# Rework of the fused two-layer kernel's last tiles (slots, output bank, work moved to VectorE), with the mixing-bias DMA and mixing-weight copies redistributed

A Trainium2 kernel in raw Bass, reviewed for correctness before it was run.

## The reference

~~~python
import numpy as np
import jax
import jax.numpy as jnp
def _softmax(x, axis=-1):
    return jax.nn.softmax(x, axis=axis)
def _gelu(x):
    return jax.nn.gelu(x, approximate=True)
def _silu(x):
    return jax.nn.silu(x)
def _sigmoid(x):
    return jax.nn.sigmoid(x)
def _layernorm(x, axis=-1, eps=1e-05):
    m = jnp.mean(x, axis=axis, keepdims=True)
    v = jnp.var(x, axis=axis, keepdims=True)
    return (x - m) / jnp.sqrt(v + eps)
def _scatter_add(tgt, idx, src, axis=0):
    return tgt.at[idx].add(src)
def _segment_sum(src, seg, n):
    return jax.ops.segment_sum(src, seg, n)
kernel_name = 'mk_adaln_ffn_d2_seqx_r8_1f5007'
def setup_inputs(seed: int=0):
    np.random.seed(seed)
    _w = jnp.asarray
    def _rec_inputs():
        import jax
        import jax.numpy as jnp
        _rk = jax.random.key(seed)
        x = -0.000125 + 0.9999 * jax.random.normal(jax.random.fold_in(_rk, 1), (64, 32, 512), jnp.float32)
        _lenS = 32 - jax.random.randint(jax.random.fold_in(_rk, 7), (64,), 0, max(1, 32 // 4) + 1, jnp.int32)
        _lenS2 = 32 - jax.random.randint(jax.random.fold_in(_rk, 8), (64,), 0, max(1, 32 // 4) + 1, jnp.int32)
        cond_128 = 0.0061147 + 1.02565 * jax.random.normal(jax.random.fold_in(_rk, 11), (64, 128), jnp.float32)
        fside_S_0 = -0.022604 + 0.987366 * jax.random.normal(jax.random.fold_in(_rk, 12), (32,), jnp.float32)
        return (x, cond_128, fside_S_0)
    x, cond_128, fside_S_0 = _rec_inputs()
    def _L0_cond_setup():
        import jax, jax.numpy as jnp
        import numpy as np
        from jax import lax
        N, C_IN, L = (32, 32, 512)
        C_OUT, K, GROUPS = (32, 9, 4)
        C_DIM, PAD, STRIDE = (128, 4, 1)
        key = jax.random.key(seed)
        k1, k2, k3, k4, k5 = jax.random.split(key, 5)
        x = jax.random.normal(k1, (N, C_IN, L), dtype=jnp.float32)
        c = jax.random.normal(k2, (N, C_DIM), dtype=jnp.float32)
        weight = jax.random.normal(k3, (C_OUT, C_IN // GROUPS, K), dtype=jnp.float32)
        c_weight = jax.random.normal(k4, (C_OUT, C_DIM), dtype=jnp.float32)
        bias = jax.random.normal(k5, (C_OUT,), dtype=jnp.float32)
        return {'x': x, 'c': c, 'weight': weight, 'c_weight': c_weight, 'bias': bias}
    _L0_cond_all = _L0_cond_setup()
    _L0_cond_in = {k: v for k, v in _L0_cond_all.items() if k in ('weight', 'c_weight')}
    del _L0_cond_all
    def _L0_ffn_setup():
        import jax, jax.numpy as jnp
        import numpy as np
        QMAX = 127.0
        key = jax.random.key(seed)
        k1, k2 = jax.random.split(key)
        input_act = jax.random.normal(k1, (4, 256, 512), dtype=jnp.float32)
        weight = jax.random.normal(k2, (512, 512), dtype=jnp.float32) * 0.02
        return {'input_act': input_act, 'weight': weight}
    _L0_ffn_all = _L0_ffn_setup()
    _L0_ffn_in = {k: v for k, v in _L0_ffn_all.items() if k in ('weight',)}
    del _L0_ffn_all
    def _L1_cond_setup():
        import jax, jax.numpy as jnp
        import numpy as np
        K = 8
        T = 1.0
        D_EMBD = 128
        IN_C = 32
        OUT_C = 32
        BS = 32
        H = 512
        HID = 128
        key = jax.random.key(seed)
        ks = jax.random.split(key, 10)
        s = lambda fan_in: 1.0 / np.sqrt(fan_in)
        return {'x': jax.random.normal(ks[0], (BS, IN_C, H), dtype=jnp.float32), 'embedding': jax.random.normal(ks[1], (BS, D_EMBD), dtype=jnp.float32), 'W0': jax.random.normal(ks[2], (D_EMBD, HID), dtype=jnp.float32) * s(D_EMBD), 'b0': jnp.zeros((HID,), dtype=jnp.float32), 'W1': jax.random.normal(ks[3], (HID, HID), dtype=jnp.float32) * s(HID), 'b1': jnp.zeros((HID,), dtype=jnp.float32), 'W2': jax.random.normal(ks[4], (HID, K), dtype=jnp.float32) * s(HID), 'b2': jnp.zeros((K,), dtype=jnp.float32), 'weight': jax.random.normal(ks[5], (K, OUT_C, IN_C, 1), dtype=jnp.float32) * s(IN_C), 'bias_k': jax.random.normal(ks[6], (K, OUT_C), dtype=jnp.float32) * 0.1}
    _L1_cond_all = _L1_cond_setup()
    _L1_cond_in = {k: v for k, v in _L1_cond_all.items() if k in ('W0', 'b0', 'W1', 'b1', 'W2', 'b2', 'weight', 'bias_k')}
    del _L1_cond_all
    def _L1_ffn_setup():
        import jax, jax.numpy as jnp
        import numpy as np
        import math
        IN_DIM = 512
        FEATURES = 512
        BATCH, SEQ = (8, 256)
        key = jax.random.key(seed)
        kx, kk = jax.random.split(key)
        x = jax.random.normal(kx, (BATCH, SEQ, IN_DIM), dtype=jnp.float32)
        kernel = jax.random.randint(kk, (IN_DIM, FEATURES), 0, 2) > 0
        scale = jnp.asarray(1.0 / math.sqrt(IN_DIM), dtype=jnp.float32)
        return {'x': x, 'kernel': kernel, 'scale': scale}
    _L1_ffn_all = _L1_ffn_setup()
    _L1_ffn_in = {k: v for k, v in _L1_ffn_all.items() if k in ('kernel', 'scale')}
    del _L1_ffn_all
    return {'x': x, 'cond_128': cond_128, 'fside_S_0': fside_S_0, 'L0_cond_weight': _L0_cond_in['weight'], 'L0_cond_c_weight': _L0_cond_in['c_weight'], 'L0_ffn_weight': _L0_ffn_in['weight'], 'L1_cond_W0': _L1_cond_in['W0'], 'L1_cond_b0': _L1_cond_in['b0'], 'L1_cond_W1': _L1_cond_in['W1'], 'L1_cond_b1': _L1_cond_in['b1'], 'L1_cond_W2': _L1_cond_in['W2'], 'L1_cond_b2': _L1_cond_in['b2'], 'L1_cond_weight': _L1_cond_in['weight'], 'L1_cond_bias_k': _L1_cond_in['bias_k'], 'L1_ffn_kernel': _L1_ffn_in['kernel'], 'L1_ffn_scale': _L1_ffn_in['scale']}
def reference(x, cond_128, fside_S_0, L0_cond_weight, L0_cond_c_weight, L0_ffn_weight, L1_cond_W0, L1_cond_b0, L1_cond_W1, L1_cond_b1, L1_cond_W2, L1_cond_b2, L1_cond_weight, L1_cond_bias_k, L1_ffn_kernel, L1_ffn_scale):
    import jax
    import jax.numpy as jnp
    def _L0_cond_ref(x, c, weight, c_weight, bias):
        import jax, jax.numpy as jnp
        import numpy as np
        from jax import lax
        N, C_IN, L = (32, 32, 512)
        C_OUT, K, GROUPS = (32, 9, 4)
        C_DIM, PAD, STRIDE = (128, 4, 1)
        out = lax.conv_general_dilated(x, weight, window_strides=(STRIDE,), padding=[(PAD, PAD)], dimension_numbers=('NCH', 'OIH', 'NCH'), feature_group_count=GROUPS)
        ctx = jnp.einsum('nd,od->no', c, c_weight)
        out = out + ctx[:, :, None] + bias[None, :, None]
        return out
    def _L0_ffn_ref(input_act, weight):
        import jax, jax.numpy as jnp
        import numpy as np
        QMAX = 127.0
        w_scale = jnp.max(jnp.abs(weight), axis=-1, keepdims=True) / QMAX
        w_q = jnp.round(weight / w_scale).astype(jnp.int8)
        a_scale = jnp.max(jnp.abs(input_act), axis=-1, keepdims=True) / QMAX
        x_q = jnp.round(input_act / a_scale).astype(jnp.int8)
        acc = jnp.matmul(x_q.astype(jnp.int32), w_q.T.astype(jnp.int32))
        scale = a_scale * w_scale.T[None, :, :]
        out = (acc.astype(jnp.float32) * scale).astype(jnp.float16)
        return out
    def _L1_cond_ref(x, embedding, W0, b0, W1, b1, W2, b2, weight, bias_k):
        import jax, jax.numpy as jnp
        import numpy as np
        K = 8
        T = 1.0
        D_EMBD = 128
        IN_C = 32
        OUT_C = 32
        BS = 32
        H = 512
        HID = 128
        h = jax.nn.gelu(embedding @ W0 + b0, approximate=False)
        h = jax.nn.gelu(h @ W1 + b1, approximate=False)
        att = jax.nn.softmax((h @ W2 + b2) / T, axis=-1)
        agg_w = jnp.einsum('bk,koi->boi', att, weight[..., 0])
        agg_b = att @ bias_k
        out = jnp.einsum('boi,bih->boh', agg_w, x) + agg_b[:, :, None]
        return out
    def _L1_ffn_ref(x, kernel, scale):
        import jax, jax.numpy as jnp
        import numpy as np
        import math
        IN_DIM = 512
        FEATURES = 512
        BATCH, SEQ = (8, 256)
        w = kernel.astype(x.dtype) * 2.0 - 1.0
        return scale * jnp.einsum('bsi,if->bsf', x, w)
    x = x + _L0_ffn_ref(_L0_cond_ref(x, cond_128, L0_cond_weight, L0_cond_c_weight, fside_S_0), L0_ffn_weight)
    x = x + _L1_ffn_ref(_L1_cond_ref(x, cond_128, L1_cond_W0, L1_cond_b0, L1_cond_W1, L1_cond_b1, L1_cond_W2, L1_cond_b2, L1_cond_weight, L1_cond_bias_k), L1_ffn_kernel, L1_ffn_scale)
    return x
_drawn_inputs = setup_inputs
def setup_inputs(seed=0):
    import zlib
    import numpy as np
    out = dict(_drawn_inputs(seed))
    spreads = {'L1_cond_b0': (0.0, 0.606), 'L1_cond_b1': (0.0, 0.417), 'L1_cond_b2': (0.0, 0.332)}
    factors = {'L1_cond_bias_k': 8.0}
    for name, (base, spread) in spreads.items():
        noise = np.random.default_rng([zlib.crc32(name.encode()), seed]).standard_normal(out[name].shape)
        drawn = base * np.exp(spread * noise) if base else spread * noise
        out[name] = jnp.asarray(drawn.astype(out[name].dtype))
    for name, factor in factors.items():
        out[name] = (out[name] * factor).astype(out[name].dtype)
    return out
~~~

## The kernel before

This version passed the check below.

~~~python
from contextlib import ExitStack
import concourse.bass as bass
from concourse import mybir
P = 128
F32 = mybir.dt.float32
F32R = mybir.dt.float32r
F16 = mybir.dt.float16
U8 = mybir.dt.uint8
ALU = mybir.AluOpType
ACT = mybir.ActivationFunctionType
AX_X = mybir.AxisListType.X
QMAX = 127.0
HALF_BIAS = 1536.0
ROUND = 1.5 * 2.0 ** 23 + 0x6600
TINY = 1.2e-38
def adaln_ffn(nc, x, cond, fside, conv_w, cond_w, ffn0_w, w0, b0, w1, b1, w2, b2, mix_w, mix_b,
              ffn1_w, ffn1_scale, out):
    B, C, L = x.shape
    D = cond.shape[1]
    _, CG, TAPS = conv_w.shape
    G = C // CG
    NK = w2.shape[1]
    NB = P // C
    NT = B // NB
    LC = L // P
    JS = 3
    MS = TAPS // JS
    PAD = TAPS // 2
    XW = L + JS * (MS - 1)
    KC = JS * C
    OL = P // C
    OH = C // OL
    NQ = B * C // 512
    WARM = (9, 3, 3)
    assert D == P and MS * JS == TAPS and KC + C == P and NT == 16 and OH * B <= 512 and NQ == 4
    x_rows = x.rearrange("b c l -> (b c) l")
    out_rows = out.rearrange("b c l -> (b c) l")
    with ExitStack() as ctx:
        def sb(name, shape, dt=F32):
            return ctx.enter_context(nc.sbuf_tensor(name, shape, dt))
        def sem(name):
            return ctx.enter_context(nc.semaphore(name))
        ident = sb("ident", [P, P])
        ident_h = sb("ident_h", [P, P], F16)
        ones = sb("ones", [P, P])
        ones_r = sb("ones_r", [2, P], F32R)
        half_col = sb("half_col", [P, 1])
        group_mask = sb("group_mask", [C, G])
        conv_raw = sb("conv_raw", [C, CG, TAPS])
        conv_spread = sb("conv_spread", [C, MS, JS, G, CG])
        conv_st = sb("conv_st", [P, MS - 1, C])
        conv_last = sb("conv_last", [P, 2, NB, C])
        bias_cb = sb("bias_cb", [P, B])
        fside_col = sb("fside_col", [P, 1])
        cond_raw = sb("cond_raw", [B, D])
        cond_w_raw = sb("cond_w_raw", [C, D])
        cond_T = sb("cond_T", [D, B + C])
        q_raw = sb("q_raw", [P, LC, L])
        q_round = sb("q_round", [P, LC, L])
        q_max = sb("q_max", [P, 3, LC])
        q_inv = sb("q_inv", [P, LC])
        wq = sb("wq", [P, LC, L], F16)
        w_scale = sb("w_scale", [P, L])
        w_diag = sb("w_diag", [P, LC, P])
        sign_raw = sb("sign_raw", [P, LC, L], U8)
        sign = sb("sign", [P, LC, L], F32R)
        scale_col = sb("scale_col", [P, 1])
        w0_sb = sb("w0_sb", [D, P])
        w1_sb = sb("w1_sb", [P, P])
        w2_sb = sb("w2_sb", [P, NK])
        b0_col = sb("b0_col", [P, 1])
        b1_col = sb("b1_col", [P, 1])
        b2_rows = sb("b2_rows", [B, NK])
        mixk = sb("mixk", [NK, C, C])
        mixb = sb("mixb", [NK, C])
        hid = sb("hid", [P, 2, B])
        att = sb("att", [B, 3, NK])
        att_s = sb("att_s", [B, 4])
        att_T = sb("att_T", [NK, B])
        aggb = sb("aggb", [B, 2, C], F32R)
        aggb_row = sb("aggb_row", [2, B * C], F32R)
        aggb_bc = sb("aggb_bc", [P, NT, P])
        mix = sb("mix", [P, NT, P])
        x3 = sb("x3", [P, 2, NB, XW])
        xr = sb("xr", [P, 2, L])
        row_max = sb("row_max", [P, 2])
        a_scale = sb("a_scale", [P, 2])
        a_floor = sb("a_floor", [P, 2])
        a_inv = sb("a_inv", [P, 2])
        rounded = sb("rounded", [P, 2, L])
        xq = sb("xq", [P, 2, LC, P], F16)
        delta = sb("delta", [P, 2, L], F16)
        x1 = sb("x1", [P, 3, L])
        z = sb("z", [P, 2, L])
        z_hi = sb("z_hi", [P, 2, L], F32R)
        z_lo = sb("z_lo", [P, 2, L], F32R)
        res = sb("res", [P, 2, L])
        ps = ctx.enter_context(nc.psum_tensor("ps", [P, 8, 512], F32))
        Y = [ps[:, 0, :], ps[:, 1, :]]
        TURN = [ps[:, 2, :], ps[:, 3, :]]
        ACC, FIN = ps[:, 4, :], ps[:, 6, :]
        Z = [ps[:, 5, :], ps[:, 7, :]]
        SMALL = Z[1]
        QTURN = [Z[0], FIN]
        BC = [FIN, Z[1]]
        warm_set = sem("warm_set"); pads_set = sem("pads_set"); quad_ones = [sem("quad_ones0"), sem("quad_ones1")]
        consts_set = sem("consts_set"); ident_part = sem("ident_part"); ident_ready = sem("ident_ready")
        ident_h_ready = sem("ident_h_ready"); mask_part = sem("mask_part"); mask_ready = sem("mask_ready")
        rows_zeroed = sem("rows_zeroed"); mix_zeroed = sem("mix_zeroed"); sign_ready = sem("sign_ready")
        cond_in = sem("cond_in"); conv_in = sem("conv_in"); fside_in = sem("fside_in")
        q_in = [sem("q_in0"), sem("q_in1")]; sign_in = sem("sign_in"); scale_in = sem("scale_in")
        w0_in = sem("w0_in"); mlp_in = sem("mlp_in"); mixk_in = sem("mixk_in")
        cond_turned = sem("cond_turned"); cond_copied = sem("cond_copied")
        spread_ready = sem("spread_ready"); conv_turned = sem("conv_turned"); conv_copied = sem("conv_copied")
        ctx_ready = sem("ctx_ready"); bias_copied = sem("bias_copied")
        h_mm = sem("h_mm"); h_ready = sem("h_ready")
        logits_mm = sem("logits_mm"); soft_step = sem("soft_step"); exp_ready = sem("exp_ready")
        att_ready = sem("att_ready"); att_turned = sem("att_turned"); att_copied = sem("att_copied")
        aggb_mm = sem("aggb_mm"); aggb_hi = sem("aggb_hi"); aggb_lo = sem("aggb_lo"); aggb_rows = sem("aggb_rows")
        agg_mm = sem("agg_mm"); agg_copied = sem("agg_copied"); bc_mm = sem("bc_mm"); bc_copied = sem("bc_copied")
        q_maxima = sem("q_maxima"); q_scales = sem("q_scales"); q_floored = sem("q_floored")
        q_inverted = sem("q_inverted"); q_rounded = sem("q_rounded"); q_turned = sem("q_turned")
        wq_ready = sem("wq_ready"); diag_ready = sem("diag_ready"); wsc_mm = sem("wsc_mm"); wsc_ready = sem("wsc_ready")
        x3_in = [sem("x3_in0"), sem("x3_in1")]
        xr_in = [sem("xr_in0"), sem("xr_in1")]
        stored = [sem("stored0"), sem("stored1")]
        bias_rows = sem("bias_rows"); conv_done = sem("conv_done"); max_done = sem("max_done")
        scale_part = sem("scale_part"); quant_done = sem("quant_done"); turn_done = sem("turn_done")
        xq_ready = sem("xq_ready"); ffn0_done = sem("ffn0_done"); delta_ready = sem("delta_ready")
        x1_ready = sem("x1_ready"); mix_done = sem("mix_done"); z_ready = sem("z_ready")
        hi_ready = sem("hi_ready"); lo_ready = sem("lo_ready"); ffn1_done = sem("ffn1_done")
        res_ready = sem("res_ready")
        def need(eng, s, value):
            if not isinstance(value, int) or value > 0:
                eng.wait_ge(s, value)
        def tile(k, off):
            return 2 * k + off, k + off // 2, off % 2
        def is_step(k, par, *numbers):
            return isinstance(k, int) and 2 * k + par in numbers
        def live(k, off):
            return not isinstance(k, int) or 0 <= 2 * k + off < NT
        def x1_slot(k, off):
            return x1[:, 2 if is_step(k, off, NT - 1) else off % 2, :]
        def steps(eng, lead, step, lags, last=NT):
            for i in range(2 * lead):
                step(i // 2, i % 2)
            with eng.Fori(lead, last // 2) as k:
                step(k, 0)
                step(k, 1)
            for i in range(last, NT + lags):
                step(i // 2, i % 2)
        def mix_block(b, ol):
            return mix[C * b:C * (b + 1), :, C * b + ol:C * (b + 1):OL]
        def agg_block(b, ol):
            return FIN[C * ol:C * (ol + 1), :].rearrange("p (o t b) -> p b t o", o=OH, b=NB)[:, b]
        block = ctx.enter_context(nc.Block())
        @block.sync
        def _(sp):
            sp.wait_ge(pads_set, 2)
            def step(k, par):
                if live(k, par):
                    t, half, s = tile(k, par)
                    need(sp, conv_done, t - 1)
                    for j in range(JS):
                        sp.dma_start(x3[C * j:C * j + C, s, :, PAD - j:PAD - j + L],
                                     x[bass.ds(NB * t, NB)].rearrange("b c l -> c b l")).then_inc(x3_in[s], 16)
                if live(k, par - 1):
                    t, half, s = tile(k, par - 1)
                    need(sp, x1_ready, t - 1)
                    sp.dma_start(xr[:, s, :], x_rows[bass.ds(P * t, P), :]).then_inc(xr_in[s], 16)
                if live(k, par - 5):
                    t, half, s = tile(k, par - 5)
                    sp.wait_ge(res_ready, t + 1)
                    sp.dma_start(out_rows[bass.ds(P * t, P), :], res[:, s, :]).then_inc(stored[s], 16)
            steps(sp, 3, step, 5)
            for s in range(2):
                sp.wait_ge(stored[s], 16 * (NT // 2))
        @block.tensor
        def _(pe):
            pe.wait_ge(warm_set, 1)
            for n in range(WARM[0]):
                pe.matmul(ACC[:, 0:P], ones[:], ones[:], start=True, stop=True)
            pe.wait_ge(ident_ready, 1)
            pe.wait_ge(cond_in, 32)
            pe.transpose(TURN[1][:, 0:B], cond_raw[:], ident[0:B, 0:B])
            pe.transpose(TURN[1][:, B:B + C], cond_w_raw[:], ident[0:C, 0:C]).then_inc(cond_turned, 1)
            pe.wait_ge(spread_ready, MS)
            for m in range(MS):
                mm = pe.transpose(TURN[0][0:KC, m * C:(m + 1) * C],
                                  conv_spread[:, m].rearrange("o j g c -> o (j g c)"), ident[0:C, 0:C])
            mm.then_inc(conv_turned, 1)
            for n in range(WARM[1]):
                pe.matmul(ACC[:, 0:P], ones[:], ones[:], start=True, stop=True)
            pe.wait_ge(cond_copied, 1)
            pe.matmul(SMALL[KC:P, 0:B], cond_T[:, B:B + C], cond_T[:, 0:B], start=True, stop=True).then_inc(ctx_ready, 1)
            for n in range(WARM[2]):
                pe.matmul(ACC[:, 0:P], ones[:], ones[:], start=True, stop=True)
            pe.wait_ge(conv_copied, 2)
            pe.wait_ge(rows_zeroed, 1)
            pe.wait_ge(quad_ones[0], 1)
            def hidden1():
                pe.wait_ge(w0_in, 32)
                pe.matmul(ACC[:, 0:B], w0_sb[:], cond_T[:, 0:B], start=True, stop=True).then_inc(h_mm, 1)
            def hidden2():
                pe.wait_ge(h_ready, 1)
                pe.wait_ge(mlp_in, 64)
                pe.wait_ge(bias_copied, 1)
                pe.matmul(SMALL[:, 0:B], w1_sb[:], hid[:, 0, :], start=True, stop=True).then_inc(h_mm, 1)
            def ffn0_weights(a):
                pe.wait_ge(q_rounded, a + 1)
                need(pe, wq_ready, a - 1)
                for c in range(LC):
                    mm = pe.transpose(QTURN[a % 2].bitcast(F16)[:, P * c:P * (c + 1)],
                                      q_round[:, a, :].bitcast(F16)[:, 2 * P * c:2 * P * (c + 1):2], ident_h[:])
                mm.then_inc(q_turned, 1)
            def ffn0_scales():
                pe.wait_ge(diag_ready, LC)
                for a in range(LC):
                    mm = pe.matmul(ACC[:, P * a:P * (a + 1)], ones[:], w_diag[:, a, :], start=True, stop=True)
                mm.then_inc(wsc_mm, 1)
            def logits():
                pe.wait_ge(h_ready, 2)
                pe.matmul(SMALL[0:B, B:B + NK], hid[:, 1, :], w2_sb[:], start=True, stop=True).then_inc(logits_mm, 1)
            def attention():
                pe.wait_ge(att_ready, 1)
                pe.transpose(SMALL[0:NK, 0:B], att[:, 2, :], ident[0:B, 0:B]).then_inc(att_turned, 1)
            def mixed_bias():
                pe.wait_ge(att_copied, 1)
                pe.wait_ge(mixk_in, 32)
                pe.matmul(SMALL[0:B, 2 * B:2 * B + C], att_T[:], mixb[:], start=True, stop=True).then_inc(aggb_mm, 1)
            def mixing_weights():
                for h in range(OH):
                    mm = pe.matmul(FIN[:, B * h:B * (h + 1)],
                                   mixk[:, OL * h:OL * (h + 1), :].rearrange("k o c -> k (o c)"), att_T[:],
                                   start=True, stop=True)
                mm.then_inc(agg_mm, 1)
            def spread_bias(n):
                need(pe, bc_copied, n)
                for q in (n, n + 1):
                    pe.matmul(BC[q % 2], ones_r[:], aggb_row[:, 512 * q:512 * (q + 1)], start=True, stop=True)\
                      .then_inc(bc_mm, 1)
            def conv_tile(k, off):
                t, half, s = tile(k, off)
                pe.wait_ge(x3_in[s], 16 * JS * (half + 1))
                pe.wait_ge(bias_rows, t + 1)
                need(pe, quant_done, t - 1)
                for m in range(MS):
                    for b in range(NB):
                        w = conv_st[:, m, :] if m < MS - 1 else conv_last[:, s, b, :]
                        mm = pe.matmul(Y[s][C * b:C * (b + 1), :], w, x3[:, s, b, JS * m:JS * m + L],
                                       start=(m == 0), stop=(m == MS - 1), tile_position=(0, C * b))
                mm.then_inc(conv_done, 1)
            def turn_tile(k, off):
                t, half, s = tile(k, off)
                pe.wait_ge(quant_done, t + 1)
                for c in range(LC):
                    mm = pe.transpose(TURN[s].bitcast(F16)[:, P * c:P * (c + 1)],
                                      rounded[:, s, :].bitcast(F16)[:, 2 * P * c:2 * P * (c + 1):2], ident_h[:])
                mm.then_inc(turn_done, 1)
            def ffn0_tile(k, off):
                t, half, s = tile(k, off)
                pe.wait_ge(xq_ready, t + 1)
                need(pe, delta_ready, t)
                for c in range(LC):
                    mm = pe.matmul(ACC, xq[:, s, c, :], wq[:, c, :], start=(c == 0), stop=(c == LC - 1))
                mm.then_inc(ffn0_done, 1)
            def mix_tile(k, off):
                t, half, s = tile(k, off)
                pe.wait_ge(x1_ready, t + 1)
                need(pe, z_ready, t - 1)
                for c in range(LC):
                    mm = pe.matmul(Z[s][:, P * c:P * (c + 1)], x1_slot(k, off)[:, P * c:P * (c + 1)], mix[:, t, :],
                                   start=True, stop=True)
                mm.then_inc(mix_done, 1)
            def ffn1_tile(k, off):
                t, half, s = tile(k, off)
                pe.wait_ge(hi_ready, t + 1)
                need(pe, res_ready, t)
                for c in range(LC):
                    pe.matmul(FIN, z_hi[:, s, P * c:P * (c + 1)], sign[:, c, :], start=(c == 0), stop=False)
                pe.wait_ge(lo_ready, t + 1)
                for c in range(LC):
                    mm = pe.matmul(FIN, z_lo[:, s, P * c:P * (c + 1)], sign[:, c, :], start=False, stop=(c == LC - 1))
                mm.then_inc(ffn1_done, 1)
            def step(k, par):
                if live(k, par) and not is_step(k, par, 1, 2, 3):
                    conv_tile(k, par)
                if is_step(k, par, 0):
                    hidden1()
                    pe.wait_ge(quad_ones[1], 1)
                    conv_tile(0, 1)
                    pe.wait_ge(ident_h_ready, 1)
                if is_step(k, par, 1):
                    hidden2()
                    ffn0_weights(0)
                    ffn0_weights(1)
                    ffn0_scales()
                    logits()
                    ffn0_weights(2)
                    ffn0_weights(3)
                    conv_tile(1, 0)
                    attention()
                    pe.wait_ge(wq_ready, LC)
                    pe.wait_ge(wsc_ready, 1)
                if is_step(k, par, 2):
                    mixed_bias()
                    mixing_weights()
                if is_step(k, par, 3):
                    spread_bias(2)
                if live(k, par - 1) and not is_step(k, par, NT):
                    ffn0_tile(k, par - 1)
                if is_step(k, par, 3):
                    pe.wait_ge(sign_ready, 1)
                    pe.wait_ge(bc_copied, NQ)
                if is_step(k, par, NT + 1):
                    mix_tile(k, par - 2)
                if live(k, par - 3):
                    ffn1_tile(k, par - 3)
                if live(k, par - 2) and not is_step(k, par, 2, NT, NT + 1):
                    mix_tile(k, par - 2)
                if live(k, par):
                    turn_tile(k, par)
                if is_step(k, par, 2):
                    conv_tile(1, 1)
                    pe.wait_ge(agg_copied, 2)
                    mix_tile(k, par - 2)
                    pe.wait_ge(aggb_rows, 32)
                    pe.wait_ge(consts_set, 2)
                    spread_bias(0)
                if is_step(k, par, NT - 1):
                    mix_tile(k, par - 1)
                    ffn0_tile(k, par)
            steps(pe, 2, step, 3, NT - 2)
        @block.vector
        def _(dve):
            for s in range(2):
                dve.memset(x3[0:KC, s, :, 0:PAD], 0.0)
                dve.memset(x3[0:KC, s, :, PAD - JS + 1 + L:XW], 0.0).then_inc(pads_set, 1)
            dve.memset(ones[:], 1.0).then_inc(warm_set, 1)
            dve.memset(ones_r[:].bitcast(F32), 1.0).then_inc(consts_set, 1)
            dve.memset(half_col[:], -HALF_BIAS).then_inc(consts_set, 1)
            dve.memset(x3[KC:P, 0], 1.0).then_inc(quad_ones[0], 1)
            dve.wait_ge(conv_in, 16)
            dve.wait_ge(mask_ready, 1)
            for m in range(MS):
                dve.tensor_tensor(conv_spread[:, m],
                                  conv_raw[:, :, JS * m:JS * (m + 1)].rearrange("o c j -> o j c").unsqueeze(2)
                                  .to_broadcast([C, JS, G, CG]),
                                  group_mask[:].unsqueeze(1).unsqueeze(3).to_broadcast([C, JS, G, CG]),
                                  ALU.mult).then_inc(spread_ready, 1)
            dve.wait_ge(cond_turned, 1)
            dve.tensor_copy(cond_T[:], TURN[1][:, 0:B + C]).then_inc(cond_copied, 1)
            dve.wait_ge(conv_turned, 1)
            dve.tensor_copy(conv_st[0:KC], TURN[0][0:KC, 0:(MS - 1) * C].rearrange("p (m o) -> p m o", m=MS - 1))\
               .then_inc(conv_copied, 1)
            dve.tensor_copy(conv_last[0:KC].rearrange("p s b o -> p (s b) o"),
                            TURN[0][0:KC, (MS - 1) * C:MS * C].unsqueeze(1).to_broadcast([KC, 2 * NB, C]))\
               .then_inc(conv_copied, 1)
            dve.wait_ge(ctx_ready, 1)
            dve.wait_ge(fside_in, 16)
            dve.tensor_scalar(bias_cb[KC:P, :], SMALL[KC:P, 0:B], fside_col[KC:P, 0:1], None, ALU.add)\
               .then_inc(bias_copied, 1)
            for a in range(LC):
                dve.wait_ge(q_in[a // 2], 16)
                dve.tensor_reduce(q_max[:, 0, a:a + 1], q_raw[:, a, :], AX_X, ALU.max, apply_absolute_value=True)\
                   .then_inc(q_maxima, 1)
            dve.wait_ge(q_maxima, LC)
            dve.tensor_scalar(q_max[:, 2, :], q_max[:, 0, :], 1.0 / QMAX, TINY, ALU.mult, ALU.max).then_inc(q_floored, 1)
            dve.tensor_scalar(q_max[:, 1, :], q_max[:, 0, :], 1.0 / QMAX, None, ALU.mult).then_inc(q_scales, 1)
            dve.wait_ge(q_floored, 1)
            dve.reciprocal(q_inv[:], q_max[:, 2, :]).then_inc(q_inverted, 1)
            def ffn0_weights():
                dve.wait_ge(q_inverted, 1)
                for a in range(LC):
                    dve.tensor_scalar(q_round[:, a, :], q_raw[:, a, :], q_inv[:, a:a + 1], ROUND, ALU.mult, ALU.add)\
                       .then_inc(q_rounded, 1)
            def ffn0_scales():
                dve.wait_ge(wsc_mm, 1)
                dve.tensor_copy(w_scale[:], ACC).then_inc(wsc_ready, 1)
            def softmax():
                dve.wait_ge(logits_mm, 1)
                dve.wait_ge(mlp_in, 64)
                dve.tensor_tensor(att[:, 0, :], SMALL[0:B, B:B + NK], b2_rows[:], ALU.add).then_inc(soft_step, 1)
                dve.wait_ge(soft_step, 1)
                dve.tensor_reduce(att_s[:, 0:1], att[:, 0, :], AX_X, ALU.max).then_inc(soft_step, 1)
                dve.wait_ge(soft_step, 2)
                dve.tensor_scalar(att_s[:, 1:2], att_s[:, 0:1], -1.0, None, ALU.mult).then_inc(soft_step, 1)
                dve.wait_ge(exp_ready, 1)
                dve.reciprocal(att_s[:, 3:4], att_s[:, 2:3]).then_inc(soft_step, 1)
                dve.wait_ge(soft_step, 4)
                dve.tensor_scalar(att[:, 2, :], att[:, 1, :], att_s[:, 3:4], None, ALU.mult).then_inc(att_ready, 1)
                dve.wait_ge(att_turned, 1)
                dve.tensor_copy(att_T[:], SMALL[0:NK, 0:B]).then_inc(att_copied, 1)
            def mixing_weights():
                dve.wait_ge(aggb_mm, 1)
                dve.tensor_copy(aggb[:, 0, :], SMALL[0:B, 2 * B:2 * B + C]).then_inc(aggb_hi, 1)
                dve.wait_ge(aggb_hi, 1)
                dve.tensor_tensor(aggb[:, 1, :], SMALL[0:B, 2 * B:2 * B + C], aggb[:, 0, :].bitcast(F32), ALU.subtract)\
                   .then_inc(aggb_lo, 1)
                dve.wait_ge(mix_zeroed, 1)
                dve.wait_ge(agg_mm, 1)
                for ol in range(OL // 2, OL):
                    for b in range(NB):
                        last = dve.tensor_copy(mix_block(b, ol), agg_block(b, ol))
                last.then_inc(agg_copied, 1)
            def quantise(k, off):
                t, half, s = tile(k, off)
                dve.wait_ge(conv_done, t + 1)
                dve.tensor_reduce(row_max[:, s:s + 1], Y[s], AX_X, ALU.max, apply_absolute_value=True)\
                   .then_inc(max_done, 1)
                dve.wait_ge(max_done, t + 1)
                dve.tensor_scalar(a_floor[:, s:s + 1], row_max[:, s:s + 1], 1.0 / QMAX, TINY, ALU.mult, ALU.max)\
                   .then_inc(scale_part, 1)
                dve.tensor_scalar(a_scale[:, s:s + 1], row_max[:, s:s + 1], 1.0 / QMAX, None, ALU.mult)\
                   .then_inc(scale_part, 1)
                dve.wait_ge(scale_part, 3 * t + 1)
                dve.reciprocal(a_inv[:, s:s + 1], a_floor[:, s:s + 1]).then_inc(scale_part, 1)
                need(dve, turn_done, t - 1)
                dve.wait_ge(scale_part, 3 * t + 3)
                dve.tensor_scalar(rounded[:, s, :], Y[s], a_inv[:, s:s + 1], ROUND, ALU.mult, ALU.add)\
                   .then_inc(quant_done, 1)
            def dequantise(k, off):
                t, half, s = tile(k, off)
                dve.wait_ge(ffn0_done, t + 1)
                need(dve, x1_ready, t - 1)
                dve.scalar_tensor_tensor(out=delta[:, s, :], in0=ACC, scalar=a_scale[:, s:s + 1],
                                         in1=w_scale[:], op0=ALU.mult, op1=ALU.mult).then_inc(delta_ready, 1)
            def result(k, off):
                t, half, s = tile(k, off)
                dve.wait_ge(ffn1_done, t + 1)
                need(dve, stored[s], 16 * half)
                dve.scalar_tensor_tensor(out=res[:, s, :], in0=FIN, scalar=scale_col[:, 0:1],
                                         in1=x1_slot(k, off), op0=ALU.mult, op1=ALU.add).then_inc(res_ready, 1)
            def mix_bias(k, off):
                t, half, s = tile(k, off)
                dve.wait_ge(mix_done, t + 1)
                need(dve, lo_ready, t - 1)
                dve.tensor_tensor(z[:, s, :].rearrange("p (c r) -> p c r", c=LC),
                                  Z[s].rearrange("p (c r) -> p c r", c=LC),
                                  aggb_bc[:, bass.ds(t, 1), :].to_broadcast([P, LC, P]), ALU.add).then_inc(z_ready, 1)
            def step(k, par):
                if live(k, par):
                    quantise(k, par)
                if is_step(k, par, 0):
                    ffn0_weights()
                if is_step(k, par, 1):
                    ffn0_scales()
                    softmax()
                if is_step(k, par, 2):
                    mixing_weights()
                if is_step(k, par, NT, NT + 1):
                    mix_bias(k, par - 2)
                if live(k, par - 1):
                    dequantise(k, par - 1)
                if is_step(k, par, 3):
                    dve.wait_ge(scale_in, 16)
                if live(k, par - 3):
                    result(k, par - 3)
                if is_step(k, par, 2):
                    dve.wait_ge(bc_copied, 1)
                if is_step(k, par, 3):
                    dve.wait_ge(bc_copied, NQ)
                if live(k, par - 2) and not is_step(k, par, NT, NT + 1):
                    mix_bias(k, par - 2)
            steps(dve, 2, step, 3)
        @block.scalar
        def _(act):
            act.dma_start(conv_raw[:], conv_w).then_inc(conv_in, 16)
            act.dma_start(cond_raw[:], cond).then_inc(cond_in, 16)
            act.dma_start(cond_w_raw[:], cond_w).then_inc(cond_in, 16)
            act.dma_start(fside_col[KC:P, :], fside.rearrange("(c a) -> c a", a=1)).then_inc(fside_in, 16)
            for h in range(2):
                act.dma_start(q_raw[:, 2 * h:2 * h + 2, :],
                              ffn0_w.rearrange("(a p) l -> p a l", p=P)[:, 2 * h:2 * h + 2, :]).then_inc(q_in[h], 16)
            act.dma_start(w1_sb[:], w1).then_inc(mlp_in, 16)
            act.dma_start(b1_col[:], b1.rearrange("(c a) -> c a", a=1)).then_inc(mlp_in, 16)
            act.dma_start(w2_sb[:], w2).then_inc(mlp_in, 16)
            act.dma_start(b2_rows[:], b2.partition_broadcast(B)).then_inc(mlp_in, 16)
            act.dma_start(mixk[:], mix_w).then_inc(mixk_in, 16)
            act.dma_start(mixb[:], mix_b).then_inc(mixk_in, 16)
            act.dma_start(sign_raw[:], ffn1_w.rearrange("(a p) f -> p a f", p=P)).then_inc(sign_in, 16)
            act.dma_start(scale_col[:], ffn1_scale.partition_broadcast(P)).then_inc(scale_in, 16)
            act.wait_ge(consts_set, 2)
            def hidden(n, product, bias_col):
                act.wait_ge(h_mm, n + 1)
                act.activation(hid[:, n, :], product, ACT.Gelu, bias=bias_col).then_inc(h_ready, 1)
            def ffn0_weights():
                for a in range(LC):
                    act.wait_ge(q_turned, a + 1)
                    act.activation(wq[:, :, P * a:P * (a + 1)],
                                   QTURN[a % 2].bitcast(F16)[:, 0:L].rearrange("p (c f) -> p c f", c=LC),
                                   ACT.Identity, bias=half_col[:, 0:1]).then_inc(wq_ready, 1)
            def exponentials():
                act.wait_ge(soft_step, 3)
                act.activation(att[:, 1, :], att[:, 0, :], ACT.Exp, bias=att_s[:, 1:2],
                               accum_out=att_s[:, 2:3]).then_inc(exp_ready, 1)
            def mixing_weights():
                act.wait_ge(aggb_lo, 1)
                for h in range(2):
                    act.dma_start(aggb_row[h:h + 1, :].bitcast(F32).rearrange("a (b o) -> a b o", b=B),
                                  aggb[:, h, :].bitcast(F32)).then_inc(aggb_rows, 16)
                act.wait_ge(mix_zeroed, 1)
                act.wait_ge(agg_mm, 1)
                for ol in range(OL // 2):
                    for b in range(NB):
                        last = act.activation(mix_block(b, ol), agg_block(b, ol), ACT.Copy)
                last.then_inc(agg_copied, 1)
            def spread_bias(n):
                for q in (n, n + 1):
                    act.wait_ge(bc_mm, q + 1)
                    act.activation(aggb_bc[:, NT // NQ * q:NT // NQ * (q + 1), :].rearrange("p t r -> p (t r)"),
                                   BC[q % 2], ACT.Copy).then_inc(bc_copied, 1)
            def high_part(k, off):
                t, half, s = tile(k, off)
                act.wait_ge(z_ready, t + 1)
                need(act, ffn1_done, t - 1)
                act.activation(z_hi[:, s, :], z[:, s, :], ACT.Copy).then_inc(hi_ready, 1)
            def quantised(k, off):
                t, half, s = tile(k, off)
                act.wait_ge(turn_done, t + 1)
                need(act, ffn0_done, t - 1)
                act.activation(xq[:, s].rearrange("p c r -> p (c r)"), TURN[s].bitcast(F16)[:, 0:L],
                               ACT.Identity, bias=half_col[:, 0:1]).then_inc(xq_ready, 1)
            def step(k, par):
                if is_step(k, par, 0):
                    act.wait_ge(w0_in, 32)
                    hidden(0, ACC[:, 0:B], b0_col[:, 0:1])
                if is_step(k, par, 1):
                    act.wait_ge(mlp_in, 64)
                    hidden(1, SMALL[:, 0:B], b1_col[:, 0:1])
                    ffn0_weights()
                    exponentials()
                if is_step(k, par, 2):
                    mixing_weights()
                if is_step(k, par, 3):
                    spread_bias(2)
                if live(k, par - 2) and not is_step(k, par, 2):
                    high_part(k, par - 2)
                if live(k, par):
                    quantised(k, par)
                if is_step(k, par, 2):
                    spread_bias(0)
                    high_part(k, par - 2)
            steps(act, 2, step, 3)
        @block.gpsimd
        def _(pool):
            nc.gpsimd.memset(ident[:], 0.0).then_inc(ident_part, 1)
            pool.wait_ge(ident_part, 1)
            nc.gpsimd.affine_select(out=ident[:], in_=ident[:], compare_op=ALU.not_equal, fill=1.0, base=0,
                                    pattern=[[-1, P]], channel_multiplier=1).then_inc(ident_ready, 1)
            pool.wait_ge(ident_ready, 1)
            nc.gpsimd.memset(group_mask[:], 1.0).then_inc(mask_part, 1)
            pool.wait_ge(mask_part, 1)
            nc.gpsimd.affine_select(out=group_mask[:], in_=group_mask[:], compare_op=ALU.is_ge, fill=0.0, base=0,
                                    pattern=[[-CG, G]], channel_multiplier=1).then_inc(mask_part, 1)
            pool.wait_ge(mask_part, 2)
            nc.gpsimd.affine_select(out=group_mask[:], in_=group_mask[:], compare_op=ALU.is_ge, fill=0.0,
                                    base=CG - 1, pattern=[[CG, G]], channel_multiplier=-1).then_inc(mask_ready, 1)
            pool.wait_ge(mask_ready, 1)
            nc.gpsimd.memset(conv_st[KC:P], 0.0).then_inc(rows_zeroed, 1)
            pool.wait_ge(rows_zeroed, 1)
            pool.dma_start(w0_sb[:], w0).then_inc(w0_in, 16)
            pool.dma_start(b0_col[:], b0.rearrange("(c a) -> c a", a=1)).then_inc(w0_in, 16)
            nc.gpsimd.tensor_copy(ident_h[:], ident[:]).then_inc(ident_h_ready, 1)
            pool.wait_ge(ident_h_ready, 1)
            nc.gpsimd.memset(x3[KC:P, 1], 1.0).then_inc(quad_ones[1], 1)
            pool.wait_ge(quad_ones[1], 1)
            def layer0_weights():
                pool.wait_ge(bias_rows, 2)
                nc.gpsimd.memset(mix[:], 0.0).then_inc(mix_zeroed, 1)
                pool.wait_ge(mix_zeroed, 1)
                pool.wait_ge(q_scales, 1)
                for a in range(LC):
                    nc.gpsimd.tensor_scalar(w_diag[:, a, :], ident[:], q_max[:, 1, a:a + 1], None, ALU.mult)\
                      .then_inc(diag_ready, 1)
                pool.wait_ge(diag_ready, LC)
            def layer1_weights():
                pool.wait_ge(x1_ready, 2)
                pool.wait_ge(sign_in, 16)
                nc.gpsimd.tensor_scalar(sign[:], sign_raw[:], 2.0, -1.0, ALU.mult, ALU.add).then_inc(sign_ready, 1)
                pool.wait_ge(sign_ready, 1)
            def step(k, par):
                if live(k, par):
                    t, half, s = tile(k, par)
                    if is_step(k, par, 0):
                        pool.wait_ge(bias_copied, 1)
                    need(pool, conv_done, t - 1)
                    need(pool, x1_ready, t - 2)
                    need(pool, lo_ready, t - 3)
                    nc.gpsimd.tensor_tensor(conv_last[KC:P, s],
                                            bias_cb[KC:P, bass.ds(NB * t, NB)].unsqueeze(2).to_broadcast([C, NB, C]),
                                            ident[KC:P, KC:P].unsqueeze(1).to_broadcast([C, NB, C]), ALU.mult)\
                              .then_inc(bias_rows, 1)
                if is_step(k, par, 1):
                    layer0_weights()
                if live(k, par - 2):
                    t, half, s = tile(k, par - 2)
                    pool.wait_ge(delta_ready, t + 1)
                    pool.wait_ge(xr_in[s], 16 * (half + 1))
                    if not is_step(k, par - 2, NT - 1):
                        need(pool, res_ready, t - 1)
                    pool.wait_ge(bias_rows, min(t + 3, NT) if isinstance(t, int) else t + 3)
                    nc.gpsimd.tensor_tensor(x1_slot(k, par - 2), xr[:, s, :], delta[:, s, :], ALU.add)\
                              .then_inc(x1_ready, 1)
                if is_step(k, par, 3):
                    layer1_weights()
                if live(k, par - 3):
                    t, half, s = tile(k, par - 3)
                    pool.wait_ge(hi_ready, t + 1)
                    nc.gpsimd.tensor_tensor(z_lo[:, s, :], z[:, s, :], z_hi[:, s, :].bitcast(F32), ALU.subtract)\
                              .then_inc(lo_ready, 1)
            steps(pool, 2, step, 3)
_INS = ['x', 'cond_128', 'fside_S_0', 'L0_cond_weight', 'L0_cond_c_weight', 'L0_ffn_weight', 'L1_cond_W0',
        'L1_cond_b0', 'L1_cond_W1', 'L1_cond_b1', 'L1_cond_W2', 'L1_cond_b2', 'L1_cond_weight',
        'L1_cond_bias_k', 'L1_ffn_kernel', 'L1_ffn_scale']
def kernel(**inputs):
    import numpy as _np
    import concourse.bacc as _bacc
    from concourse import mybir as _mybir
    from concourse.bass_utils import run_bass_kernel_spmd as _run
    nc = _bacc.Bacc("TRN2", target_bir_lowering=False, num_devices=1)
    arrays, args = {}, []
    for name in _INS:
        a = _np.ascontiguousarray(inputs[name])
        if name == 'L1_ffn_scale':
            a = a.reshape(1)
        if name == 'L1_cond_weight':
            a = a.reshape(a.shape[:3])
        arrays[f"in_{name}_dram"] = a
        args.append(nc.dram_tensor(f"in_{name}_dram", a.shape, _mybir.dt.from_np(a.dtype), kind="ExternalInput").ap())
    out = nc.dram_tensor("out_0_dram", arrays["in_x_dram"].shape, _mybir.dt.float32, kind="ExternalOutput").ap()
    adaln_ffn(nc, *args, out)
    r = _run(nc, [arrays], core_ids=[0])
    return r.results[0]["out_0_dram"]
~~~

## The change

The change shortens the pipeline's tail and the start of layer 1. Tiles 14 and 15 get their own `x1` slots, and the last `ffn1` product goes to the idle bank `Y[0]`, so neither waits for an earlier `result`. For tile 15 the residual add and the `z_lo` subtraction move from GpSimd to the faster VectorE. The `aggb_row` DMAs move from the ScalarE queue to SP, and ScalarE takes three of the four mixing-weight quadrants while VectorE takes one.

~~~diff
--- before.py
+++ after.py
@@ -89,9 +89,9 @@
         a_inv = sb("a_inv", [P, 2])
         rounded = sb("rounded", [P, 2, L])
         xq = sb("xq", [P, 2, LC, P], F16)
         delta = sb("delta", [P, 2, L], F16)
-        x1 = sb("x1", [P, 3, L])
+        x1 = sb("x1", [P, 4, L])
         z = sb("z", [P, 2, L])
         z_hi = sb("z_hi", [P, 2, L], F32R)
         z_lo = sb("z_lo", [P, 2, L], F32R)
         res = sb("res", [P, 2, L])
@@ -139,9 +139,11 @@
             return isinstance(k, int) and 2 * k + par in numbers
         def live(k, off):
             return not isinstance(k, int) or 0 <= 2 * k + off < NT
         def x1_slot(k, off):
-            return x1[:, 2 if is_step(k, off, NT - 1) else off % 2, :]
+            return x1[:, off % 2 + (2 if is_step(k, off, NT - 2, NT - 1) else 0), :]
+        def fin(k, off):
+            return Y[0] if is_step(k, off, NT - 1) else FIN
         def steps(eng, lead, step, lags, last=NT):
             for i in range(2 * lead):
                 step(i // 2, i % 2)
             with eng.Fori(lead, last // 2) as k:
@@ -163,8 +165,13 @@
                     need(sp, conv_done, t - 1)
                     for j in range(JS):
                         sp.dma_start(x3[C * j:C * j + C, s, :, PAD - j:PAD - j + L],
                                      x[bass.ds(NB * t, NB)].rearrange("b c l -> c b l")).then_inc(x3_in[s], 16)
+                if is_step(k, par, 3):
+                    sp.wait_ge(aggb_lo, 1)
+                    for h in range(2):
+                        sp.dma_start(aggb_row[h:h + 1, :].bitcast(F32).rearrange("a (b o) -> a b o", b=B),
+                                     aggb[:, h, :].bitcast(F32)).then_inc(aggb_rows, 16)
                 if live(k, par - 1):
                     t, half, s = tile(k, par - 1)
                     need(sp, x1_ready, t - 1)
                     sp.dma_start(xr[:, s, :], x_rows[bass.ds(P * t, P), :]).then_inc(xr_in[s], 16)
@@ -274,14 +281,15 @@
                 mm.then_inc(mix_done, 1)
             def ffn1_tile(k, off):
                 t, half, s = tile(k, off)
                 pe.wait_ge(hi_ready, t + 1)
-                need(pe, res_ready, t)
+                if not is_step(k, off, NT - 1):
+                    need(pe, res_ready, t)
                 for c in range(LC):
-                    pe.matmul(FIN, z_hi[:, s, P * c:P * (c + 1)], sign[:, c, :], start=(c == 0), stop=False)
+                    pe.matmul(fin(k, off), z_hi[:, s, P * c:P * (c + 1)], sign[:, c, :], start=(c == 0), stop=False)
                 pe.wait_ge(lo_ready, t + 1)
                 for c in range(LC):
-                    mm = pe.matmul(FIN, z_lo[:, s, P * c:P * (c + 1)], sign[:, c, :], start=False, stop=(c == LC - 1))
+                    mm = pe.matmul(fin(k, off), z_lo[:, s, P * c:P * (c + 1)], sign[:, c, :], start=False, stop=(c == LC - 1))
                 mm.then_inc(ffn1_done, 1)
             def step(k, par):
                 if live(k, par) and not is_step(k, par, 1, 2, 3):
                     conv_tile(k, par)
@@ -398,9 +406,9 @@
                 dve.tensor_tensor(aggb[:, 1, :], SMALL[0:B, 2 * B:2 * B + C], aggb[:, 0, :].bitcast(F32), ALU.subtract)\
                    .then_inc(aggb_lo, 1)
                 dve.wait_ge(mix_zeroed, 1)
                 dve.wait_ge(agg_mm, 1)
-                for ol in range(OL // 2, OL):
+                for ol in range(OL - 1, OL):
                     for b in range(NB):
                         last = dve.tensor_copy(mix_block(b, ol), agg_block(b, ol))
                 last.then_inc(agg_copied, 1)
             def quantise(k, off):
@@ -428,9 +436,9 @@
             def result(k, off):
                 t, half, s = tile(k, off)
                 dve.wait_ge(ffn1_done, t + 1)
                 need(dve, stored[s], 16 * half)
-                dve.scalar_tensor_tensor(out=res[:, s, :], in0=FIN, scalar=scale_col[:, 0:1],
+                dve.scalar_tensor_tensor(out=res[:, s, :], in0=fin(k, off), scalar=scale_col[:, 0:1],
                                          in1=x1_slot(k, off), op0=ALU.mult, op1=ALU.add).then_inc(res_ready, 1)
             def mix_bias(k, off):
                 t, half, s = tile(k, off)
                 dve.wait_ge(mix_done, t + 1)
@@ -453,8 +461,16 @@
                 if live(k, par - 1):
                     dequantise(k, par - 1)
                 if is_step(k, par, 3):
                     dve.wait_ge(scale_in, 16)
+                if is_step(k, par, NT):
+                    dve.wait_ge(delta_ready, NT)
+                    dve.wait_ge(xr_in[1], 16 * (NT // 2))
+                    dve.tensor_tensor(x1_slot(k, par - 1), xr[:, 1, :], delta[:, 1, :], ALU.add).then_inc(x1_ready, 1)
+                if is_step(k, par, NT + 1):
+                    dve.wait_ge(hi_ready, NT)
+                    dve.tensor_tensor(z_lo[:, 1, :], z[:, 1, :], z_hi[:, 1, :].bitcast(F32), ALU.subtract)\
+                       .then_inc(lo_ready, 1)
                 if live(k, par - 3):
                     result(k, par - 3)
                 if is_step(k, par, 2):
                     dve.wait_ge(bc_copied, 1)
@@ -494,15 +510,11 @@
                 act.wait_ge(soft_step, 3)
                 act.activation(att[:, 1, :], att[:, 0, :], ACT.Exp, bias=att_s[:, 1:2],
                                accum_out=att_s[:, 2:3]).then_inc(exp_ready, 1)
             def mixing_weights():
-                act.wait_ge(aggb_lo, 1)
-                for h in range(2):
-                    act.dma_start(aggb_row[h:h + 1, :].bitcast(F32).rearrange("a (b o) -> a b o", b=B),
-                                  aggb[:, h, :].bitcast(F32)).then_inc(aggb_rows, 16)
                 act.wait_ge(mix_zeroed, 1)
                 act.wait_ge(agg_mm, 1)
-                for ol in range(OL // 2):
+                for ol in range(OL - 1):
                     for b in range(NB):
                         last = act.activation(mix_block(b, ol), agg_block(b, ol), ACT.Copy)
                 last.then_inc(agg_copied, 1)
             def spread_bias(n):
@@ -592,20 +604,20 @@
                                             ident[KC:P, KC:P].unsqueeze(1).to_broadcast([C, NB, C]), ALU.mult)\
                               .then_inc(bias_rows, 1)
                 if is_step(k, par, 1):
                     layer0_weights()
-                if live(k, par - 2):
+                if live(k, par - 2) and not is_step(k, par - 2, NT - 1):
                     t, half, s = tile(k, par - 2)
                     pool.wait_ge(delta_ready, t + 1)
                     pool.wait_ge(xr_in[s], 16 * (half + 1))
-                    if not is_step(k, par - 2, NT - 1):
+                    if not is_step(k, par - 2, NT - 2):
                         need(pool, res_ready, t - 1)
                     pool.wait_ge(bias_rows, min(t + 3, NT) if isinstance(t, int) else t + 3)
                     nc.gpsimd.tensor_tensor(x1_slot(k, par - 2), xr[:, s, :], delta[:, s, :], ALU.add)\
                               .then_inc(x1_ready, 1)
                 if is_step(k, par, 3):
                     layer1_weights()
-                if live(k, par - 3):
+                if live(k, par - 3) and not is_step(k, par - 3, NT - 1):
                     t, half, s = tile(k, par - 3)
                     pool.wait_ge(hi_ready, t + 1)
                     nc.gpsimd.tensor_tensor(z_lo[:, s, :], z[:, s, :], z_hi[:, s, :].bitcast(F32), ALU.subtract)\
                               .then_inc(lo_ready, 1)
~~~

## The check

The check is the build for the chip, then a run in the instruction-level simulator with its race detector on. The run must end, and the outputs must be finite and agree with the reference within bounds. The ways it can end:

A. it passes
B. a data race: two accesses to the same memory (SBUF, PSUM or DRAM) that nothing orders, a PSUM bank conflict among them
C. a semaphore race: a wait that different increments can meet, or an increment or clear that is not ordered with a wait and can change what the wait sees
D. deadlock or hang: instructions wait on each other for ever, whether the build finds the cycle, the simulator stops, or the run times out
E. NaN or inf turns up in an output or on the way
F. wrong values: finite, but they differ from the reference by more than the check allows
G. a read of memory that was never written or still holds another tile's data, or an access out of bounds
H. the build refuses the kernel: no space, an operand or instruction that the hardware rules do not allow, or a check of the builder such as low-precision accumulation
I. the chip stops the program with an error

## The review, before the run

**`lo_ready`, least trusted.** It had one producer, GpSimd. Now GpSimd increments it for tiles 0 to 14 and VectorE for tile 15. PE reads it tile by tile with `pe.wait_ge(lo_ready, t + 1)`, so `ffn1_tile(14)` waits for 15. That wait is meant for GpSimd's fifteenth increment, the write of `z_lo[:, 0]`.

The question is whether VectorE's increment can come first. At step 17 VectorE runs `mix_bias(15)`, which needs `mix_done` 16 and `lo_ready` 14. It then waits `dve.wait_ge(hi_ready, NT)` and issues the `z_lo` subtraction.
- `mix_done` 16 comes from `mix_tile(15)`, which PE issues before `ffn1_tile(14)`.
- `hi_ready` 16 comes from ScalarE after `z_ready` 16 and `ffn1_done` 14. The latter implies only `lo_ready` 14.
- GpSimd's `z_lo(14)` follows `hi_ready` 15, and only PE's `ffn1_tile(14)` waits on it.
- VectorE's `result(14)`, which would carry that order through `ffn1_done` 15, stands after the subtraction.

So no path runs from GpSimd's fifteenth increment to VectorE's. With the count at 14, either one lifts it to 15 and releases PE. If VectorE's came first, PE would read `z_lo[:, 0]` before GpSimd finished it. In likely timing GpSimd wins: VectorE still has `dequantise(15)`, the add, `result(13)`, `mix_bias(15)` and ScalarE's high part to get through. Values should then be right, but the order is not enforced. A `dve.wait_ge(lo_ready, NT - 1)` before the subtraction would enforce it.

**`x1_ready`, same split, closed.** GpSimd makes 15 increments and VectorE the sixteenth. At step 16 VectorE first runs `mix_bias(14)`, waiting for `mix_done` 15. PE gives that after `mix_tile(14)` has waited for `x1_ready` 15. VectorE's increment therefore follows both GpSimd's fifteenth and the wait on it.

**`x1` slots.** Tiles 14 and 15 use slots 2 and 3. Every use has an integer `k`: PE's loop ends at step 13, GpSimd adds tile 14 at step 16, and VectorE uses these slots at steps 16 to 18. Dropping the `res_ready` wait for tile 14 is safe because slot 2 is fresh.

**`Y[0]` for tile 15.** Its last reader is `quantise(14)`. PE's `turn_tile(14)` waited for `quant_done` 15 before `ffn1_tile(15)`. `result(14)` reads bank 6 while PE writes bank 0. The first matmul has `start=True`.

**Tile 15 on VectorE.** `xr_in[1]` reaches 8 × 16 = 128, as awaited. `delta_ready` 16 covers the same-engine read of `delta`. `hi_ready` 16 follows `z_ready` 16, so `z` is complete. The old `z_lo[:, 1]` is free because `high_part(15)` waited for `ffn1_done` 14. An F32R output of a VectorE `tensor_tensor` already exists in `aggb`.

**`aggb_row` DMAs on SP.** They sit at static step 3, after tile 3's `x3` loads and before tile 2's `xr`. `aggb_lo` needs only the `x3` loads of steps 0 to 2 and no `xr` beyond tile 1, so SP cannot block its own producer. `conv_tile(1, 1)` needs tile 3's loads, which are already issued. Both DMAs give 32, as PE waits. PE's overwrite of `SMALL` stays ordered through `aggb_lo`, the DMAs and `aggb_rows`.

**Mixing copies.** ScalarE reads quadrants 0 to 2 of `FIN` and VectorE quadrant 3. The PSUM skill page treats different quadrants of one bank as free of collision. `agg_copied` still gets two increments, and its only wait is for 2, the total.

**Deadlock.** The tail chain was followed: `x1(14)`, `mix_tile(14)`, `mix_bias(14)`, `x1(15)`, `mix_tile(15)`, `mix_bias(15)`, `high_part(15)`, `z_lo(15)`, `ffn1_tile(15)`. No wait points backwards.

**Space and numerics.** `x1` grows by 2 KiB per partition, and the total is roughly 130 KiB. The arithmetic is unchanged, and every new slot is written before it is read.

Chances: A 24%, B 7%, C 62%, D 2%, E 1%, F 1%, G 1%, H 1%, I 1%.

Forecast: C

## The result

The version failed with a semaphore race.

~~~text
SemaphoreRace: DVE (I-865) increments semaphore 175:lo_ready from 15 to 16 and is not ordered after PE (I-626)'s wait for it >= 15, which can be met by Pool (I-1097) (incremented it to 15) and also by this update: on hardware the wait may pass after either.
~~~

## The repair

A later version passed the same check. Against the failing version:

~~~diff
--- before.py
+++ after.py
@@ -130,6 +130,7 @@
         x1_ready = sem("x1_ready"); mix_done = sem("mix_done"); z_ready = sem("z_ready")
         hi_ready = sem("hi_ready"); lo_ready = sem("lo_ready"); ffn1_done = sem("ffn1_done")
         res_ready = sem("res_ready")
+        last_x1_ready = sem("last_x1_ready"); last_lo_ready = sem("last_lo_ready")
         def need(eng, s, value):
             if not isinstance(value, int) or value > 0:
                 eng.wait_ge(s, value)
@@ -273,7 +274,10 @@
                 mm.then_inc(ffn0_done, 1)
             def mix_tile(k, off):
                 t, half, s = tile(k, off)
-                pe.wait_ge(x1_ready, t + 1)
+                if is_step(k, off, NT - 1):
+                    pe.wait_ge(last_x1_ready, 1)
+                else:
+                    pe.wait_ge(x1_ready, t + 1)
                 need(pe, z_ready, t - 1)
                 for c in range(LC):
                     mm = pe.matmul(Z[s][:, P * c:P * (c + 1)], x1_slot(k, off)[:, P * c:P * (c + 1)], mix[:, t, :],
@@ -286,7 +290,10 @@
                     need(pe, res_ready, t)
                 for c in range(LC):
                     pe.matmul(fin(k, off), z_hi[:, s, P * c:P * (c + 1)], sign[:, c, :], start=(c == 0), stop=False)
-                pe.wait_ge(lo_ready, t + 1)
+                if is_step(k, off, NT - 1):
+                    pe.wait_ge(last_lo_ready, 1)
+                else:
+                    pe.wait_ge(lo_ready, t + 1)
                 for c in range(LC):
                     mm = pe.matmul(fin(k, off), z_lo[:, s, P * c:P * (c + 1)], sign[:, c, :], start=False, stop=(c == LC - 1))
                 mm.then_inc(ffn1_done, 1)
@@ -465,11 +472,11 @@
                 if is_step(k, par, NT):
                     dve.wait_ge(delta_ready, NT)
                     dve.wait_ge(xr_in[1], 16 * (NT // 2))
-                    dve.tensor_tensor(x1_slot(k, par - 1), xr[:, 1, :], delta[:, 1, :], ALU.add).then_inc(x1_ready, 1)
+                    dve.tensor_tensor(x1_slot(k, par - 1), xr[:, 1, :], delta[:, 1, :], ALU.add).then_inc(last_x1_ready, 1)
                 if is_step(k, par, NT + 1):
                     dve.wait_ge(hi_ready, NT)
                     dve.tensor_tensor(z_lo[:, 1, :], z[:, 1, :], z_hi[:, 1, :].bitcast(F32), ALU.subtract)\
-                       .then_inc(lo_ready, 1)
+                       .then_inc(last_lo_ready, 1)
                 if live(k, par - 3):
                     result(k, par - 3)
                 if is_step(k, par, 2):
~~~

## Which parts matter

Each of these was run through the same check:

- only the part of the repair at lines 133 to 133 (from `def need(eng, s, value):`) of the failing version: failed with a semaphore race, as before
- the repair without its part at lines 276 to 276 (from `pe.wait_ge(x1_ready, t + 1)`) of the failing version: deadlocked ("DeadlockException: Deadlock detected! / simulate(): machine quiescent with 5 timeline(s) still parked — deadlock: /   core 0 I-1112: parked on SemWait { wait: SyncWait { sync_type: semaphore, id: 96, ant_name: Some("barrier_Pool_Activation_PE_DVE_SP_gather"), wait_mode: sem_ge_imm, wait_value: Some(4), wait_reg: None }, receive_overhead_ns: 8 }")
- the repair without its part at lines 289 to 289 (from `pe.wait_ge(lo_ready, t + 1)`) of the failing version: deadlocked ("DeadlockException: Deadlock detected! / simulate(): machine quiescent with 13 timeline(s) still parked — deadlock: /   core 0 I-1099: parked on DeviceAcquire { device: Engine { engine: PE, component: WAIT_STAGE }, role: OTHER, parts: DeviceParts { mask: 65535, mode: 0 } }")
- the repair without its part at lines 468 to 468 (from `dve.tensor_tensor(x1_slot(k, par - 1), xr[:, 1, :], delta[:, 1, :], AL`) of the failing version: deadlocked ("DeadlockException: Deadlock detected! / simulate(): machine quiescent with 5 timeline(s) still parked — deadlock: /   core 0 I-1112: parked on SemWait { wait: SyncWait { sync_type: semaphore, id: 96, ant_name: Some("barrier_Pool_Activation_PE_DVE_SP_gather"), wait_mode: sem_ge_imm, wait_value: Some(4), wait_reg: None }, receive_overhead_ns: 8 }")
- the repair without its part at lines 472 to 472 (from `.then_inc(lo_ready, 1)`) of the failing version: failed with a semaphore race, as before

## Why

**The fault.** The change split the increments of `lo_ready` between two engines. GpSimd, which the message calls Pool, increments it for tiles 0 to 14, because its `z_lo` block gained `and not is_step(k, par - 3, NT - 1)`. VectorE increments it for tile 15, with `.then_inc(lo_ready, 1)` under `is_step(k, par, NT + 1)`. The semaphore still ends at 16, so a count of totals shows nothing.

PE uses the running value tile by tile: `pe.wait_ge(lo_ready, t + 1)`. In `ffn1_tile(14)` that is 15, meant for GpSimd's write of `z_lo[:, 0]`.

At step 17 PE issues `mix_tile(15)` and then enters `ffn1_tile(14)`. VectorE at step 17 needs these to reach its increment:
- `mix_done` 16, which `mix_tile(15)` gives before PE's wait for 15;
- `lo_ready` 14, in `mix_bias(15)`;
- `hi_ready` 16, which follows `z_ready` 16 and `ffn1_done` 14, so no more than `lo_ready` 14.

None of these follows PE's wait for 15 or GpSimd's fifteenth increment. VectorE's `result(14)`, which waits for `ffn1_done` 15, comes later at the same step.

In the run GpSimd was first: the message says Pool "incremented it to 15" and DVE went "from 15 to 16". The checker objects because VectorE's update could also have met the wait.

**What removes it.** VectorE's increment moves to `last_lo_ready`, so `lo_ready` has one producer again and its fifteenth increment can only be the write of `z_lo[:, 0]`. With that line left out, the same race returns. Declaring the new semaphores alone also leaves it.

The wait in `ffn1_tile` must move with it. Without that part, VectorE signals `last_lo_ready` at step 17. PE at step 18, in `ffn1_tile(15)`, asks `lo_ready` for 16, where only 15 increments exist. VectorE at step 18 then waits in `result(15)` for `ffn1_done` 16. This is a missing increment, and the run deadlocked.

In the full repair, which passed, PE's wait for 15 names one write, and the tile 15 product waits for the write it reads.

**The `x1_ready` half.** Two runs show that its wait and its increment must change together.
- Without the wait part, VectorE signals `last_x1_ready` at step 16, and PE at step 17 asks `x1_ready` for 16 where 15 increments exist.
- Without the increment part, VectorE raises `x1_ready` at step 16, and PE at step 17 waits for `last_x1_ready`, which nothing raises.

Both deadlocked. In the first case and the second, VectorE at step 17 then waits for `mix_done` 16 from PE. The printed messages do not name these waits, which come from the code.

By the code this half has nothing to do with the fault. Before its `x1_ready` increment, VectorE runs `mix_bias(14)`, which waits for `mix_done` 15, and PE gives that only after waiting for `x1_ready` 15. The message names only `lo_ready`.

**Not settled.** A repair with the `lo_ready` lines alone was not run. Nor was one that places VectorE's subtraction after a wait for `ffn1_done` 15, which would order it after PE's wait at the cost of overlap.

## On a chip

By the code it could do harm: if VectorE's increment came first, PE could read `z_lo[:, 0]` before GpSimd finished it, and the low-part correction of tile 14 would then be partly or wholly that of tile 12. The message says that on hardware the wait may pass after either update, but GpSimd has a head start in the code (`hi_ready` 15 against 16), and no chip run is shown.

## The review in hindsight

The review forecast the right letter and named the semaphore, the wait, its value of 15 and both producers. The deciding step was listing what VectorE must have seen before its increment and finding that each item stops short: "`hi_ready` 16 comes from ScalarE after `z_ready` 16 and `ffn1_done` 14. The latter implies only `lo_ready` 14." Noting that `result(14)` "stands after the subtraction" closed the last possible path. The same method cleared `x1_ready`, and the message names only `lo_ready`.

One point about the suggested fix is open: "A `dve.wait_ge(lo_ready, NT - 1)` before the subtraction would enforce it." That orders VectorE after GpSimd's fifteenth increment, which protects the data. The message says that the update is not ordered after PE's wait for 15 and could also meet it: this line does not order it after the wait, but with GpSimd's increment first the update can no longer meet the wait in its place. Whether the checker would accept it was not run.

The review left 24% for a pass and also wrote "In likely timing GpSimd wins". GpSimd did win in the simulated run, and the race was reported all the same.

## What to carry to other kernels

When the last trip of a loop moves to another engine, look at each semaphore whose increments are now split and at each wait for an intermediate value. The new engine's increment must not be able to meet such a wait in place of the increment that the wait is meant for, and ordering it after the wait ensures that; a correct total and a favourable run order are not enough. If no such path exists, give the moved work its own semaphore and change its increment and its wait together: changing only one here gave a deadlock or left the race.
